# GNN residual layernorm: all sixteen row groups run through one uniform loop, with a three-slot ring, a piecewise last load and the PSUM evacuation shared between engines

A Trainium2 kernel in raw Bass, reviewed for correctness before it was run.

## The reference

~~~python
import numpy as np
import jax
import jax.numpy as jnp
def _softmax(x, axis=-1):
    return jax.nn.softmax(x, axis=axis)
def _gelu(x):
    return jax.nn.gelu(x, approximate=True)
def _silu(x):
    return jax.nn.silu(x)
def _sigmoid(x):
    return jax.nn.sigmoid(x)
def _layernorm(x, axis=-1, eps=1e-05):
    m = jnp.mean(x, axis=axis, keepdims=True)
    v = jnp.var(x, axis=axis, keepdims=True)
    return (x - m) / jnp.sqrt(v + eps)
def _scatter_add(tgt, idx, src, axis=0):
    return tgt.at[idx].add(src)
def _segment_sum(src, seg, n):
    return jax.ops.segment_sum(src, seg, n)
kernel_name = 'mk_adj_resnorm_d1_adj_r2_59a106'
def setup_inputs(seed: int=0):
    np.random.seed(seed)
    _w = jnp.asarray
    def _rec_inputs():
        import jax
        import jax.numpy as jnp
        _gk = jax.random.key(seed)
        x = -0.000929 + 1 * jax.random.normal(jax.random.fold_in(_gk, 1), (8192, 64), jnp.float32)
        _a = jax.random.bernoulli(jax.random.fold_in(_gk, 2), 0.000488281, (8192, 8192))
        _a = jnp.logical_or(_a, jnp.swapaxes(_a, -1, -2))
        _a = jnp.logical_or(_a, jnp.eye(8192, dtype=bool))
        _af = _a.astype(jnp.float32)
        _af = _af * jax.random.uniform(jax.random.fold_in(_gk, 3), (8192, 8192), jnp.float32, 0.05, 6.10351e-05)
        adj = _af
        return (x, adj)
    x, adj = _rec_inputs()
    def _L0_gnn_setup():
        import jax, jax.numpy as jnp
        import numpy as np
        N, D = (8192, 64)
        key = jax.random.key(seed)
        k1, k2, k3, k4 = jax.random.split(key, 4)
        X = jax.random.normal(k1, (N, D), dtype=jnp.float32)
        A_hat = jax.random.uniform(k2, (N, N), dtype=jnp.float32) / N
        w = jax.random.uniform(k3, (N,), dtype=jnp.float32)
        W_agg = jax.random.normal(k4, (D, D), dtype=jnp.float32) * (1.0 / np.sqrt(D))
        return {'X': X, 'A_hat': A_hat, 'w': w, 'W_agg': W_agg}
    _L0_gnn_all = _L0_gnn_setup()
    _L0_gnn_in = {k: v for k, v in _L0_gnn_all.items() if k in ('w', 'W_agg')}
    del _L0_gnn_all
    return {'x': x, 'adj': adj, 'L0_gnn_w': _L0_gnn_in['w'], 'L0_gnn_W_agg': _L0_gnn_in['W_agg']}
def reference(x, adj, L0_gnn_w, L0_gnn_W_agg):
    import jax
    import jax.numpy as jnp
    def _L0_gnn_ref(X, A_hat, w, W_agg):
        import jax, jax.numpy as jnp
        import numpy as np
        N, D = (8192, 64)
        agg = A_hat @ (X @ W_agg)
        aggregated_term = w[:, None] * jax.nn.relu(agg)
        residual_term = (1.0 - w)[:, None] * X
        return aggregated_term + residual_term
    x = _layernorm(x + _L0_gnn_ref(x, adj, L0_gnn_w, L0_gnn_W_agg), axis=-1)
    return x
_drawn_inputs = setup_inputs
def setup_inputs(seed=0):
    import zlib
    import numpy as np
    out = dict(_drawn_inputs(seed))
    spreads = {}
    factors = {}
    for name, (base, spread) in spreads.items():
        noise = np.random.default_rng([zlib.crc32(name.encode()), seed]).standard_normal(out[name].shape)
        drawn = base * np.exp(spread * noise) if base else spread * noise
        out[name] = jnp.asarray(drawn.astype(out[name].dtype))
    for name, factor in factors.items():
        out[name] = (out[name] * factor).astype(out[name].dtype)
    return out
~~~

## The kernel before

This version passed the check below.

~~~python
import concourse.bass as bass
from concourse import mybir
from contextlib import ExitStack
P = 128
D = 64
EPS = 1e-5
HALVES = 1
MAIN_SLOTS = 4
MID_SLOTS = 3
LAST_SLOTS = 1
SUB = 64
MAIN_LOADS = (32, 32)
MID_LOADS = (16, 12, 12, 8, 8, 4, 2, 2)
LAST_LOADS = (10, 12, 12, 10, 7, 5, 4, 2, 2)
def gnn_residual_layernorm(nc, x, adj_main, adj_mid, adj_last, w, w_agg, out):
    fp32 = mybir.dt.float32
    ALU = mybir.AluOpType
    ACT = mybir.ActivationFunctionType
    AX = mybir.AxisListType
    T = x.shape[0] // P
    G = adj_main.shape[0]
    MID, LAST = G, G + 1
    MID_T0 = G * MAIN_SLOTS
    LAST_T0 = MID_T0 + MID_SLOTS
    COLS, MID_COLS = MAIN_SLOTS * P, MID_SLOTS * P
    C = len(MAIN_LOADS)
    SLOT = max(MAIN_LOADS) * COLS
    LAST_AT = T * MID_COLS
    assert SUB == T == sum(MAIN_LOADS) == sum(MID_LOADS) == sum(LAST_LOADS) and LAST_T0 + LAST_SLOTS == T
    assert LAST_AT + T * P <= C * SLOT and LAST_AT > (C - 1) * SLOT
    DVE_PRE = 2
    DVE_GROUP, VAR_STEP = 7, 6
    LAST_STEP0 = DVE_PRE + LAST * DVE_GROUP
    LAST_VAR_STEP = 4
    ctx = ExitStack()
    with ctx:
        def sb(name, shape):
            return ctx.enter_context(nc.sbuf_tensor(name, shape, fp32))
        def psum(name, shape):
            return ctx.enter_context(nc.psum_tensor(name, shape, fp32))
        def sem(name):
            return ctx.enter_context(nc.semaphore(name))
        ring = sb("ring", [P, C * SLOT])
        x_sb = sb("x_sb", [P, T, D])
        res = sb("res", [P, T, D])
        w_sb = sb("w_sb", [P, T])
        two_minus_w = sb("two_minus_w", [P, T])
        wagg2 = sb("wagg2", [P, D])
        eps = sb("eps", [P, 1])
        aggT = sb("aggT", [P, COLS])
        y = sb("y", [P, MAIN_SLOTS, D])
        sq = sb("sq", [P, MAIN_SLOTS, D])
        rowsum = sb("rowsum", [P, MAIN_SLOTS])
        varsum = sb("varsum", [P, MAIN_SLOTS])
        std = sb("std", [P, MAIN_SLOTS])
        rstd = sb("rstd", [P, MAIN_SLOTS])
        y_last = sb("y_last", [P, D])
        rstd_last = sb("rstd_last", [P, 1])
        std_last = sb("std_last", [P, 1])
        stats = sb("stats", [P, 6])
        mv = sb("mv", [P, 2])
        bank = psum("bank", [P, 8, 512])
        acc = bank[:, 0]
        mid_acc = bank[:, 1, 0:MID_COLS]
        last_acc = bank[:, 2, 0:P]
        rows_ps = bank[:, 3, 0:MAIN_SLOTS * D]
        mid_rows = bank[:, 4, 0:MID_SLOTS * D]
        last_rows = bank[:, 5, 0:D]
        loaded = [sem(f"loaded{c}") for c in range(C)]
        mid_loaded = [sem(f"mid_loaded{k}") for k in range(len(MID_LOADS))]
        last_loaded = [sem(f"last_loaded{k}") for k in range(len(LAST_LOADS))]
        slot_free = sem("slot_free")
        x_in, w_in, wagg_in = sem("x_in"), sem("w_in"), sem("wagg_in")
        eps_ready = sem("eps_ready")
        mid_done, last_done = sem("mid_done"), sem("last_done")
        agg_copied = sem("agg_copied")
        rows_done = sem("rows_done")
        dve_step = sem("dve_step")
        std_ready = sem("std_ready")
        out_ready = sem("out_ready")
        stored = sem("stored")
        out_rows = out.rearrange("(p t) d -> p t d", p=P)
        block = ctx.enter_context(nc.Block())
        @block.sync
        def _(sp):
            sp.dma_start(x_sb[:], x.rearrange("(p t) d -> p t d", p=P)).then_inc(x_in, 16)
            sp.dma_start(w_sb[:], w.rearrange("(p t) -> p t", p=P)).then_inc(w_in, 16)
            def main_load(c, load):
                j, n = sum(MAIN_LOADS[:c]), MAIN_LOADS[c]
                sp.dma_start(ring[:, c * SLOT:c * SLOT + n * COLS], load[:, :, j:j + n].rearrange("o q s n -> (o q) (s n)")
                             ).then_inc(loaded[c], 16)
            for c in range(C):
                main_load(c, adj_main[0:1, 0])
            with sp.Fori(1, G) as g:
                for c in range(C):
                    sp.wait_ge(slot_free, g * C + (c + 1 - C))
                    main_load(c, adj_main[bass.ds(g, 1), 0])
            j, freed = 0, 0
            for k, n in enumerate(MID_LOADS):
                while freed * SLOT < (j + n) * MID_COLS:
                    freed += 1
                    sp.wait_ge(slot_free, (G - 1) * C + freed)
                sp.dma_start(ring[:, j * MID_COLS:(j + n) * MID_COLS],
                             adj_mid[0, :, j:j + n].rearrange("q s n -> q (s n)")).then_inc(mid_loaded[k], 16)
                j += n
            sp.wait_ge(slot_free, G * C)
            j = 0
            for k, n in enumerate(LAST_LOADS):
                sp.dma_start(ring[:, LAST_AT + j * P:LAST_AT + (j + n) * P],
                             adj_last[:, j:j + n].rearrange("q s n -> q (s n)")).then_inc(last_loaded[k], 16)
                j += n
            sp.wait_ge(out_ready, LAST)
            sp.dma_start(out_rows[:, 0:LAST_T0], res[:, 0:LAST_T0]).then_inc(stored, 16)
        @block.gpsimd
        def _(pool):
            nc.gpsimd.memset(eps[:], EPS).then_inc(eps_ready, 1)
        @block.tensor
        def _(pe):
            pe.wait_ge(x_in, 16)
            pe.wait_ge(wagg_in, 32)
            def contract(into, at, cols, j0, n):
                for s in range(n):
                    j = j0 + s
                    last = nc.tensor.matmul(into[j % 2 * D:(j % 2 + 1) * D, 0:cols], x_sb[:, j],
                                            ring[:, at + s * cols:at + (s + 1) * cols], start=j < 2, stop=j >= T - 2)
                return last
            def turn_back(rows, n, copied):
                pe.wait_ge(agg_copied, copied)
                for i in range(n):
                    last = nc.tensor.matmul(rows[:, i * D:(i + 1) * D], aggT[:, i * P:(i + 1) * P], wagg2[:], start=True, stop=True)
                last.then_inc(rows_done, 1)
            with pe.Fori(0, G) as g:
                for c in range(C):
                    pe.wait_ge(loaded[c], g * 16 + 16)
                    contract(acc, c * SLOT, COLS, sum(MAIN_LOADS[:c]), MAIN_LOADS[c]).then_inc(slot_free, 1)
                pe.wait_ge(dve_step, g * DVE_GROUP + DVE_PRE)
                turn_back(rows_ps, MAIN_SLOTS, g + 1)
            j = 0
            for k, n in enumerate(MID_LOADS):
                pe.wait_ge(mid_loaded[k], 16)
                last = contract(mid_acc, j * MID_COLS, MID_COLS, j, n)
                j += n
            last.then_inc(mid_done, 1)
            turn_back(mid_rows, MID_SLOTS, MID + 1)
            j = 0
            for k, n in enumerate(LAST_LOADS):
                pe.wait_ge(last_loaded[k], 16)
                last = contract(last_acc, LAST_AT + j * P, P, j, n)
                j += n
            last.then_inc(last_done, 1)
            turn_back(last_rows, LAST_SLOTS, LAST + 1)
        @block.scalar
        def _(act):
            for h in range(2):
                act.dma_start(wagg2[h * D:(h + 1) * D, :], w_agg).then_inc(wagg_in, 16)
            nc.scalar.preload_act_table_set("sqrt_and_others")
            act.wait_ge(eps_ready, 1)
            def std_of(out_std, var, scale, var_step):
                act.wait_ge(dve_step, var_step)
                nc.scalar.activation(out_std, var, ACT.Sqrt, bias=eps[:, 0:1], scale=scale).then_inc(std_ready, 1)
            with act.Fori(0, G) as g:
                act.wait_ge(slot_free, g * C + C)
                nc.scalar.copy(aggT[:], acc).then_inc(agg_copied, 1)
                std_of(std[:], varsum[:], 1.0 / D, g * DVE_GROUP + (DVE_PRE + VAR_STEP))
                act.wait_ge(out_ready, g + 1)
            act.wait_ge(mid_done, 1)
            nc.scalar.copy(aggT[:, 0:MID_COLS], mid_acc).then_inc(agg_copied, 1)
            std_of(std[:, 0:MID_SLOTS], varsum[:, 0:MID_SLOTS], 1.0 / D, MID * DVE_GROUP + (DVE_PRE + VAR_STEP))
            act.wait_ge(last_done, 1)
            nc.scalar.copy(aggT[:, 0:P], last_acc).then_inc(agg_copied, 1)
            std_of(std_last[:], mv[:, 1:2], 1.0, LAST_STEP0 + LAST_VAR_STEP)
            act.wait_ge(out_ready, LAST + 1)
            act.dma_start(out_rows[:, LAST_T0:T], res[:, LAST_T0:T]).then_inc(stored, 16)
            act.wait_ge(stored, 2 * 16)
        @block.vector
        def _(dve):
            def step(instruction, count):
                instruction.then_inc(dve_step, 1)
                dve.wait_ge(dve_step, count)
            def over_row(v):
                return v.rearrange("p (n o) -> p n o", o=1).to_broadcast([P, v.shape[1], D])
            dve.wait_ge(w_in, 16)
            step(nc.vector.tensor_scalar(two_minus_w[:], w_sb[:], -1.0, 2.0, ALU.mult, ALU.add), 1)
            dve.wait_ge(x_in, 16)
            step(nc.vector.tensor_tensor(res[:], x_sb[:], over_row(two_minus_w[:]), ALU.mult), DVE_PRE)
            def normalise(g, t0, n, base):
                v, s, residual = y[:, 0:n], sq[:, 0:n], res[:, bass.ds(t0, n)]
                step(nc.vector.tensor_tensor(v, v, residual, ALU.add), base + 2)
                step(nc.vector.tensor_reduce(rowsum[:, 0:n], v, AX.X, ALU.add), base + 3)
                step(nc.vector.scalar_tensor_tensor(out=v, in0=over_row(rowsum[:, 0:n]), scalar=-1.0 / D, in1=v,
                                                    op0=ALU.mult, op1=ALU.add), base + 4)
                step(nc.vector.tensor_tensor(s, v, v, ALU.mult), base + 5)
                step(nc.vector.tensor_reduce(varsum[:, 0:n], s, AX.X, ALU.add), base + VAR_STEP)
                dve.wait_ge(std_ready, g + 1)
                step(nc.vector.reciprocal(rstd[:, 0:n], std[:, 0:n]), base + DVE_GROUP)
                nc.vector.tensor_tensor(residual, v, over_row(rstd[:, 0:n]), ALU.mult).then_inc(out_ready, 1)
            def weigh(rows, t0, n, base):
                step(nc.vector.scalar_tensor_tensor(out=y[:, 0:n], in0=rows.rearrange("p (n d) -> p n d", d=D), scalar=0.0,
                                                    in1=over_row(w_sb[:, bass.ds(t0, n)]), op0=ALU.max, op1=ALU.mult), base + 1)
            with dve.Fori(0, G) as g:
                base = g * DVE_GROUP + DVE_PRE
                dve.wait_ge(rows_done, g + 1)
                weigh(rows_ps, g * MAIN_SLOTS, MAIN_SLOTS, base)
                normalise(g, g * MAIN_SLOTS, MAIN_SLOTS, base)
            base = MID * DVE_GROUP + DVE_PRE
            dve.wait_ge(rows_done, MID + 1)
            weigh(mid_rows, MID_T0, MID_SLOTS, base)
            normalise(MID, MID_T0, MID_SLOTS, base)
            v, t = y_last[:], LAST_T0
            dve.wait_ge(rows_done, LAST + 1)
            step(nc.vector.tensor_scalar(v, last_rows, 0.0, w_sb[:, t:t + 1], ALU.max, ALU.mult), LAST_STEP0 + 1)
            step(nc.vector.tensor_tensor(v, v, res[:, t], ALU.add), LAST_STEP0 + 2)
            step(nc.vector.bn_stats(stats[:], v), LAST_STEP0 + 3)
            step(nc.vector.bn_aggr(mv[:], stats[:]), LAST_STEP0 + LAST_VAR_STEP)
            dve.wait_ge(std_ready, LAST + 1)
            step(nc.vector.reciprocal(rstd_last[:], std_last[:]), LAST_STEP0 + 5)
            nc.vector.tensor_scalar(res[:, t], v, mv[:, 0:1], rstd_last[:, 0:1], ALU.subtract, ALU.mult).then_inc(out_ready, 1)
def kernel(x, adj, L0_gnn_w, L0_gnn_W_agg):
    import numpy as np
    import concourse.bacc as bacc
    from concourse.bass_utils import run_bass_kernel_spmd
    n = x.shape[0]
    t = n // P
    c = t // SUB
    g = (t - MID_SLOTS - LAST_SLOTS) // MAIN_SLOTS
    mid_t0 = g * MAIN_SLOTS
    last_t0 = mid_t0 + MID_SLOTS
    a = np.asarray(adj).reshape(P, t, P, t)
    main = a[:, :mid_t0].reshape(P, g, MAIN_SLOTS // HALVES, HALVES, P, c, SUB).transpose(1, 5, 4, 6, 3, 2, 0)
    mid = a[:, mid_t0:last_t0].reshape(P, MID_SLOTS // HALVES, HALVES, P, c, SUB).transpose(4, 3, 5, 2, 1, 0)
    last = a[:, last_t0:].reshape(P, LAST_SLOTS // HALVES, HALVES, P, t).transpose(3, 4, 2, 1, 0)
    arrays = {
        "x_dram": np.ascontiguousarray(x),
        "adj_main_dram": np.ascontiguousarray(main).reshape(g, c, P, SUB, MAIN_SLOTS * P),
        "adj_mid_dram": np.ascontiguousarray(mid).reshape(c, P, SUB, MID_SLOTS * P),
        "adj_last_dram": np.ascontiguousarray(last).reshape(P, t, LAST_SLOTS * P),
        "w_dram": np.ascontiguousarray(L0_gnn_w),
        "w_agg_dram": np.ascontiguousarray(L0_gnn_W_agg),
    }
    nc = bacc.Bacc("TRN2", target_bir_lowering=False, num_devices=1)
    args = [nc.dram_tensor(name, v.shape, mybir.dt.from_np(v.dtype), kind="ExternalInput").ap() for name, v in arrays.items()]
    out = nc.dram_tensor("out_dram", x.shape, mybir.dt.float32, kind="ExternalOutput").ap()
    gnn_residual_layernorm(nc, *args, out)
    r = run_bass_kernel_spmd(nc, [arrays], core_ids=[0])
    return r.results[0]["out_dram"]
~~~

## The change

The adjacency ring becomes three slots of 22, 22 and 20 blocks. The last slot of the last group arrives in shrinking pieces, so that the tensor engine can start on each piece as it lands. The copy of the accumulated product out of PSUM is split between ScalarE and VectorE, two tiles each, to shorten the step between the contraction and the `wagg2` matmuls.

~~~diff
--- before.py
+++ after.py
@@ -5,34 +5,30 @@
 D = 64
 EPS = 1e-5
 HALVES = 1
 MAIN_SLOTS = 4
-MID_SLOTS = 3
-LAST_SLOTS = 1
+MID_SLOTS = 4
+LAST_SLOTS = 4
 SUB = 64
-MAIN_LOADS = (32, 32)
-MID_LOADS = (16, 12, 12, 8, 8, 4, 2, 2)
-LAST_LOADS = (10, 12, 12, 10, 7, 5, 4, 2, 2)
+LOADS = (22, 22, 20)
+LAST_PIECES = (8, 4, 4, 2, 1, 1)
 def gnn_residual_layernorm(nc, x, adj_main, adj_mid, adj_last, w, w_agg, out):
     fp32 = mybir.dt.float32
     ALU = mybir.AluOpType
     ACT = mybir.ActivationFunctionType
     AX = mybir.AxisListType
     T = x.shape[0] // P
-    G = adj_main.shape[0]
-    MID, LAST = G, G + 1
-    MID_T0 = G * MAIN_SLOTS
-    LAST_T0 = MID_T0 + MID_SLOTS
-    COLS, MID_COLS = MAIN_SLOTS * P, MID_SLOTS * P
-    C = len(MAIN_LOADS)
-    SLOT = max(MAIN_LOADS) * COLS
-    LAST_AT = T * MID_COLS
-    assert SUB == T == sum(MAIN_LOADS) == sum(MID_LOADS) == sum(LAST_LOADS) and LAST_T0 + LAST_SLOTS == T
-    assert LAST_AT + T * P <= C * SLOT and LAST_AT > (C - 1) * SLOT
+    MAIN = adj_main.shape[0]
+    G = MAIN + 2
+    LAST_T0 = T - LAST_SLOTS
+    COLS = MAIN_SLOTS * P
+    C = len(LOADS)
+    SLOT = max(LOADS) * COLS
+    ACT_TILES = 2
+    assert SUB == T == sum(LOADS) and sum(LAST_PIECES) == LOADS[-1] and G * MAIN_SLOTS == T == 64
+    assert MID_SLOTS == LAST_SLOTS == MAIN_SLOTS
     DVE_PRE = 2
     DVE_GROUP, VAR_STEP = 7, 6
-    LAST_STEP0 = DVE_PRE + LAST * DVE_GROUP
-    LAST_VAR_STEP = 4
     ctx = ExitStack()
     with ctx:
         def sb(name, shape):
             return ctx.enter_context(nc.sbuf_tensor(name, shape, fp32))
@@ -45,36 +41,25 @@
         res = sb("res", [P, T, D])
         w_sb = sb("w_sb", [P, T])
         two_minus_w = sb("two_minus_w", [P, T])
         wagg2 = sb("wagg2", [P, D])
-        eps = sb("eps", [P, 1])
+        eps, one = sb("eps", [P, 1]), sb("one", [P, 1])
         aggT = sb("aggT", [P, COLS])
         y = sb("y", [P, MAIN_SLOTS, D])
         sq = sb("sq", [P, MAIN_SLOTS, D])
         rowsum = sb("rowsum", [P, MAIN_SLOTS])
         varsum = sb("varsum", [P, MAIN_SLOTS])
         std = sb("std", [P, MAIN_SLOTS])
         rstd = sb("rstd", [P, MAIN_SLOTS])
-        y_last = sb("y_last", [P, D])
-        rstd_last = sb("rstd_last", [P, 1])
-        std_last = sb("std_last", [P, 1])
-        stats = sb("stats", [P, 6])
-        mv = sb("mv", [P, 2])
         bank = psum("bank", [P, 8, 512])
         acc = bank[:, 0]
-        mid_acc = bank[:, 1, 0:MID_COLS]
-        last_acc = bank[:, 2, 0:P]
-        rows_ps = bank[:, 3, 0:MAIN_SLOTS * D]
-        mid_rows = bank[:, 4, 0:MID_SLOTS * D]
-        last_rows = bank[:, 5, 0:D]
+        rows_ps = bank[:, 1, 0:MAIN_SLOTS * D]
         loaded = [sem(f"loaded{c}") for c in range(C)]
-        mid_loaded = [sem(f"mid_loaded{k}") for k in range(len(MID_LOADS))]
-        last_loaded = [sem(f"last_loaded{k}") for k in range(len(LAST_LOADS))]
+        piece_loaded = [sem(f"piece_loaded{k}") for k in range(1, len(LAST_PIECES))]
         slot_free = sem("slot_free")
         x_in, w_in, wagg_in = sem("x_in"), sem("w_in"), sem("wagg_in")
         eps_ready = sem("eps_ready")
-        mid_done, last_done = sem("mid_done"), sem("last_done")
-        agg_copied = sem("agg_copied")
+        act_copied, dve_copied = sem("act_copied"), sem("dve_copied")
         rows_done = sem("rows_done")
         dve_step = sem("dve_step")
         std_ready = sem("std_ready")
         out_ready = sem("out_ready")
@@ -84,93 +69,81 @@
         @block.sync
         def _(sp):
             sp.dma_start(x_sb[:], x.rearrange("(p t) d -> p t d", p=P)).then_inc(x_in, 16)
             sp.dma_start(w_sb[:], w.rearrange("(p t) -> p t", p=P)).then_inc(w_in, 16)
-            def main_load(c, load):
-                j, n = sum(MAIN_LOADS[:c]), MAIN_LOADS[c]
-                sp.dma_start(ring[:, c * SLOT:c * SLOT + n * COLS], load[:, :, j:j + n].rearrange("o q s n -> (o q) (s n)")
+            def load(c, group):
+                j, n = sum(LOADS[:c]), LOADS[c]
+                sp.dma_start(ring[:, c * SLOT:c * SLOT + n * COLS], group[:, :, j:j + n].rearrange("o q s n -> (o q) (s n)")
                              ).then_inc(loaded[c], 16)
             for c in range(C):
-                main_load(c, adj_main[0:1, 0])
-            with sp.Fori(1, G) as g:
+                load(c, adj_main[0:1, 0])
+            with sp.Fori(1, MAIN) as g:
                 for c in range(C):
                     sp.wait_ge(slot_free, g * C + (c + 1 - C))
-                    main_load(c, adj_main[bass.ds(g, 1), 0])
-            j, freed = 0, 0
-            for k, n in enumerate(MID_LOADS):
-                while freed * SLOT < (j + n) * MID_COLS:
-                    freed += 1
-                    sp.wait_ge(slot_free, (G - 1) * C + freed)
-                sp.dma_start(ring[:, j * MID_COLS:(j + n) * MID_COLS],
-                             adj_mid[0, :, j:j + n].rearrange("q s n -> q (s n)")).then_inc(mid_loaded[k], 16)
-                j += n
-            sp.wait_ge(slot_free, G * C)
-            j = 0
-            for k, n in enumerate(LAST_LOADS):
-                sp.dma_start(ring[:, LAST_AT + j * P:LAST_AT + (j + n) * P],
-                             adj_last[:, j:j + n].rearrange("q s n -> q (s n)")).then_inc(last_loaded[k], 16)
-                j += n
-            sp.wait_ge(out_ready, LAST)
+                    load(c, adj_main[bass.ds(g, 1), 0])
+            for c in range(C):
+                sp.wait_ge(slot_free, MAIN * C + (c + 1 - C))
+                load(c, adj_mid[0:1])
+            last = adj_last.rearrange("(o q) s n -> o q s n", o=1)
+            for c in range(C - 1):
+                sp.wait_ge(slot_free, (MAIN + 1) * C + (c + 1 - C))
+                load(c, last)
+            sp.wait_ge(slot_free, (MAIN + 1) * C)
+            j, at = sum(LOADS[:-1]), (C - 1) * SLOT
+            for k, n in enumerate(LAST_PIECES):
+                sp.dma_start(ring[:, at:at + n * COLS], adj_last[:, j:j + n].rearrange("q s n -> q (s n)")
+                             ).then_inc(piece_loaded[k - 1] if k else loaded[C - 1], 16)
+                j, at = j + n, at + n * COLS
+            sp.wait_ge(out_ready, G - 1)
             sp.dma_start(out_rows[:, 0:LAST_T0], res[:, 0:LAST_T0]).then_inc(stored, 16)
         @block.gpsimd
         def _(pool):
             nc.gpsimd.memset(eps[:], EPS).then_inc(eps_ready, 1)
+            for piece in piece_loaded:
+                nc.gpsimd.memset(one[:], 1.0).then_inc(piece, 1)
         @block.tensor
         def _(pe):
-            pe.wait_ge(x_in, 16)
-            pe.wait_ge(wagg_in, 32)
-            def contract(into, at, cols, j0, n):
+            def contract(at, j0, n):
                 for s in range(n):
                     j = j0 + s
-                    last = nc.tensor.matmul(into[j % 2 * D:(j % 2 + 1) * D, 0:cols], x_sb[:, j],
-                                            ring[:, at + s * cols:at + (s + 1) * cols], start=j < 2, stop=j >= T - 2)
+                    last = nc.tensor.matmul(acc[j % 2 * D:(j % 2 + 1) * D], x_sb[:, j],
+                                            ring[:, at + s * COLS:at + (s + 1) * COLS], start=j < 2, stop=j >= T - 2)
                 return last
-            def turn_back(rows, n, copied):
-                pe.wait_ge(agg_copied, copied)
-                for i in range(n):
-                    last = nc.tensor.matmul(rows[:, i * D:(i + 1) * D], aggT[:, i * P:(i + 1) * P], wagg2[:], start=True, stop=True)
+            with pe.Fori(0, G) as g:
+                pe.wait_ge(x_in, 16)
+                pe.wait_ge(wagg_in, 32)
+                for c in range(C - 1):
+                    pe.wait_ge(loaded[c], g * 16 + 16)
+                    contract(c * SLOT, sum(LOADS[:c]), LOADS[c]).then_inc(slot_free, 1)
+                pe.wait_ge(loaded[C - 1], g * 16 + 16)
+                j, at = sum(LOADS[:-1]), (C - 1) * SLOT
+                for k, n in enumerate(LAST_PIECES):
+                    if k:
+                        pe.wait_ge(piece_loaded[k - 1], (g + 1) // G * 16 + 1)
+                    last = contract(at, j, n)
+                    j, at = j + n, at + n * COLS
+                last.then_inc(slot_free, 1)
+                pe.wait_ge(dve_step, g * DVE_GROUP + DVE_PRE)
+                for i in range(MAIN_SLOTS):
+                    if i < ACT_TILES:
+                        pe.wait_ge(act_copied, g * ACT_TILES + (i + 1))
+                    else:
+                        pe.wait_ge(dve_copied, g * (MAIN_SLOTS - ACT_TILES) + (i + 1 - ACT_TILES))
+                    last = nc.tensor.matmul(rows_ps[:, i * D:(i + 1) * D], aggT[:, i * P:(i + 1) * P], wagg2[:], start=True, stop=True)
                 last.then_inc(rows_done, 1)
-            with pe.Fori(0, G) as g:
-                for c in range(C):
-                    pe.wait_ge(loaded[c], g * 16 + 16)
-                    contract(acc, c * SLOT, COLS, sum(MAIN_LOADS[:c]), MAIN_LOADS[c]).then_inc(slot_free, 1)
-                pe.wait_ge(dve_step, g * DVE_GROUP + DVE_PRE)
-                turn_back(rows_ps, MAIN_SLOTS, g + 1)
-            j = 0
-            for k, n in enumerate(MID_LOADS):
-                pe.wait_ge(mid_loaded[k], 16)
-                last = contract(mid_acc, j * MID_COLS, MID_COLS, j, n)
-                j += n
-            last.then_inc(mid_done, 1)
-            turn_back(mid_rows, MID_SLOTS, MID + 1)
-            j = 0
-            for k, n in enumerate(LAST_LOADS):
-                pe.wait_ge(last_loaded[k], 16)
-                last = contract(last_acc, LAST_AT + j * P, P, j, n)
-                j += n
-            last.then_inc(last_done, 1)
-            turn_back(last_rows, LAST_SLOTS, LAST + 1)
         @block.scalar
         def _(act):
             for h in range(2):
                 act.dma_start(wagg2[h * D:(h + 1) * D, :], w_agg).then_inc(wagg_in, 16)
             nc.scalar.preload_act_table_set("sqrt_and_others")
             act.wait_ge(eps_ready, 1)
-            def std_of(out_std, var, scale, var_step):
-                act.wait_ge(dve_step, var_step)
-                nc.scalar.activation(out_std, var, ACT.Sqrt, bias=eps[:, 0:1], scale=scale).then_inc(std_ready, 1)
             with act.Fori(0, G) as g:
                 act.wait_ge(slot_free, g * C + C)
-                nc.scalar.copy(aggT[:], acc).then_inc(agg_copied, 1)
-                std_of(std[:], varsum[:], 1.0 / D, g * DVE_GROUP + (DVE_PRE + VAR_STEP))
+                for i in range(ACT_TILES):
+                    nc.scalar.copy(aggT[:, i * P:(i + 1) * P], acc[:, i * P:(i + 1) * P]).then_inc(act_copied, 1)
+                act.wait_ge(dve_step, g * DVE_GROUP + (DVE_PRE + VAR_STEP))
+                nc.scalar.activation(std[:], varsum[:], ACT.Sqrt, bias=eps[:, 0:1], scale=1.0 / D).then_inc(std_ready, 1)
                 act.wait_ge(out_ready, g + 1)
-            act.wait_ge(mid_done, 1)
-            nc.scalar.copy(aggT[:, 0:MID_COLS], mid_acc).then_inc(agg_copied, 1)
-            std_of(std[:, 0:MID_SLOTS], varsum[:, 0:MID_SLOTS], 1.0 / D, MID * DVE_GROUP + (DVE_PRE + VAR_STEP))
-            act.wait_ge(last_done, 1)
-            nc.scalar.copy(aggT[:, 0:P], last_acc).then_inc(agg_copied, 1)
-            std_of(std_last[:], mv[:, 1:2], 1.0, LAST_STEP0 + LAST_VAR_STEP)
-            act.wait_ge(out_ready, LAST + 1)
             act.dma_start(out_rows[:, LAST_T0:T], res[:, LAST_T0:T]).then_inc(stored, 16)
             act.wait_ge(stored, 2 * 16)
         @block.vector
         def _(dve):
@@ -182,40 +155,27 @@
             dve.wait_ge(w_in, 16)
             step(nc.vector.tensor_scalar(two_minus_w[:], w_sb[:], -1.0, 2.0, ALU.mult, ALU.add), 1)
             dve.wait_ge(x_in, 16)
             step(nc.vector.tensor_tensor(res[:], x_sb[:], over_row(two_minus_w[:]), ALU.mult), DVE_PRE)
-            def normalise(g, t0, n, base):
-                v, s, residual = y[:, 0:n], sq[:, 0:n], res[:, bass.ds(t0, n)]
-                step(nc.vector.tensor_tensor(v, v, residual, ALU.add), base + 2)
-                step(nc.vector.tensor_reduce(rowsum[:, 0:n], v, AX.X, ALU.add), base + 3)
-                step(nc.vector.scalar_tensor_tensor(out=v, in0=over_row(rowsum[:, 0:n]), scalar=-1.0 / D, in1=v,
-                                                    op0=ALU.mult, op1=ALU.add), base + 4)
-                step(nc.vector.tensor_tensor(s, v, v, ALU.mult), base + 5)
-                step(nc.vector.tensor_reduce(varsum[:, 0:n], s, AX.X, ALU.add), base + VAR_STEP)
-                dve.wait_ge(std_ready, g + 1)
-                step(nc.vector.reciprocal(rstd[:, 0:n], std[:, 0:n]), base + DVE_GROUP)
-                nc.vector.tensor_tensor(residual, v, over_row(rstd[:, 0:n]), ALU.mult).then_inc(out_ready, 1)
-            def weigh(rows, t0, n, base):
-                step(nc.vector.scalar_tensor_tensor(out=y[:, 0:n], in0=rows.rearrange("p (n d) -> p n d", d=D), scalar=0.0,
-                                                    in1=over_row(w_sb[:, bass.ds(t0, n)]), op0=ALU.max, op1=ALU.mult), base + 1)
             with dve.Fori(0, G) as g:
                 base = g * DVE_GROUP + DVE_PRE
+                residual = res[:, bass.ds(g * MAIN_SLOTS, MAIN_SLOTS)]
+                dve.wait_ge(slot_free, g * C + C)
+                for i in range(ACT_TILES, MAIN_SLOTS):
+                    nc.vector.tensor_copy(aggT[:, i * P:(i + 1) * P], acc[:, i * P:(i + 1) * P]).then_inc(dve_copied, 1)
                 dve.wait_ge(rows_done, g + 1)
-                weigh(rows_ps, g * MAIN_SLOTS, MAIN_SLOTS, base)
-                normalise(g, g * MAIN_SLOTS, MAIN_SLOTS, base)
-            base = MID * DVE_GROUP + DVE_PRE
-            dve.wait_ge(rows_done, MID + 1)
-            weigh(mid_rows, MID_T0, MID_SLOTS, base)
-            normalise(MID, MID_T0, MID_SLOTS, base)
-            v, t = y_last[:], LAST_T0
-            dve.wait_ge(rows_done, LAST + 1)
-            step(nc.vector.tensor_scalar(v, last_rows, 0.0, w_sb[:, t:t + 1], ALU.max, ALU.mult), LAST_STEP0 + 1)
-            step(nc.vector.tensor_tensor(v, v, res[:, t], ALU.add), LAST_STEP0 + 2)
-            step(nc.vector.bn_stats(stats[:], v), LAST_STEP0 + 3)
-            step(nc.vector.bn_aggr(mv[:], stats[:]), LAST_STEP0 + LAST_VAR_STEP)
-            dve.wait_ge(std_ready, LAST + 1)
-            step(nc.vector.reciprocal(rstd_last[:], std_last[:]), LAST_STEP0 + 5)
-            nc.vector.tensor_scalar(res[:, t], v, mv[:, 0:1], rstd_last[:, 0:1], ALU.subtract, ALU.mult).then_inc(out_ready, 1)
+                step(nc.vector.scalar_tensor_tensor(out=y[:], in0=rows_ps.rearrange("p (n d) -> p n d", d=D), scalar=0.0,
+                                                    in1=over_row(w_sb[:, bass.ds(g * MAIN_SLOTS, MAIN_SLOTS)]),
+                                                    op0=ALU.max, op1=ALU.mult), base + 1)
+                step(nc.vector.tensor_tensor(y[:], y[:], residual, ALU.add), base + 2)
+                step(nc.vector.tensor_reduce(rowsum[:], y[:], AX.X, ALU.add), base + 3)
+                step(nc.vector.scalar_tensor_tensor(out=y[:], in0=over_row(rowsum[:]), scalar=-1.0 / D, in1=y[:],
+                                                    op0=ALU.mult, op1=ALU.add), base + 4)
+                step(nc.vector.tensor_tensor(sq[:], y[:], y[:], ALU.mult), base + 5)
+                step(nc.vector.tensor_reduce(varsum[:], sq[:], AX.X, ALU.add), base + VAR_STEP)
+                dve.wait_ge(std_ready, g + 1)
+                step(nc.vector.reciprocal(rstd[:], std[:]), base + DVE_GROUP)
+                nc.vector.tensor_tensor(residual, y[:], over_row(rstd[:]), ALU.mult).then_inc(out_ready, 1)
 def kernel(x, adj, L0_gnn_w, L0_gnn_W_agg):
     import numpy as np
     import concourse.bacc as bacc
     from concourse.bass_utils import run_bass_kernel_spmd
~~~

## The check

The check is the build for the chip, then a run in the instruction-level simulator with its race detector on. The run must end, and the outputs must be finite and agree with the reference within bounds. The ways it can end:

A. it passes
B. a data race: two accesses to the same memory (SBUF, PSUM or DRAM) that nothing orders, a PSUM bank conflict among them
C. a semaphore race: a wait that different increments can meet, or an increment or clear that is not ordered with a wait and can change what the wait sees
D. deadlock or hang: instructions wait on each other for ever, whether the build finds the cycle, the simulator stops, or the run times out
E. NaN or inf turns up in an output or on the way
F. wrong values: finite, but they differ from the reference by more than the check allows
G. a read of memory that was never written or still holds another tile's data, or an access out of bounds
H. the build refuses the kernel: no space, an operand or instruction that the hardware rules do not allow, or a check of the builder such as low-precision accumulation
I. the chip stops the program with an error

## The review, before the run

Sizes: T = 64, MAIN = 14, G = 16, C = 3, COLS = 512, SLOT = 11264. The ring takes 132 KiB per partition. With `x_sb`, `res` and the small tiles the total is about 169 KiB, which fits. About 20 semaphores are used.

**Ring and `slot_free`.** PE adds three per trip.
- Main loads wait for 3g + c - 2. For g = 1, c = 0 that is 1, when slot 0 has been consumed.
- The mid load waits for 40 + c, and group 13 chunk 0 gives 40.
- The last load waits for 43 and 44, then 45 before the pieces.
- Each wait names exactly the previous use of its slot. Safe.

**`loaded[c]`.** Each receives 16 DMAs, 256 in all; the first piece supplies the sixteenth for c = 2. Reuse is gated by `slot_free`, so no two DMAs are in flight on one semaphore. Safe.

**`piece_loaded`.**
- Pool adds 1 and the final DMA adds 16.
- PE waits for `(g + 1) // G * 16 + 1`, which is 1 for g = 0..14 and 17 for g = 15.
- The DMA is issued after `slot_free` reaches 45, hence after PE's trip-14 wait, so only the memset can meet the wait for 1.
- The counts are right. Mixing a compute increment with a DMA on one semaphore departs from the usual dedicated-semaphore rule, and `//` on a loop value is new here, so a little risk remains.
- Piece offsets 8, 4, 4, 2, 1, 1 match on SP and PE.

**`one`.** Five Pool memsets write the same tile with no wait between them. The values are identical and never read. A detector that asks for a semaphore between same-engine writes could object.

**`acc` (bank 0).**
- PE writes all 512 columns. ScalarE then reads columns 0–255 and VectorE reads 256–511.
- PE's next contraction comes after `act_copied` 2g+2 and `dve_copied` 2g+2, so PE against the readers is ordered.
- The two readers are not ordered with each other. ScalarE starts on `act.wait_ge(slot_free, g * C + C)` and VectorE on `dve.wait_ge(slot_free, g * C + C)`: the same semaphore and the same value.
- Both then run two [128, 128] copies over every partition of one 2 KiB bank. No semaphore runs from either copy to the other before PE collects both.
- The Trainium skill's "PSUM — Partial Sum Buffer" page says that any two different engines on one bank and quadrant at once collide, ScalarE read against VectorE read and disjoint columns included.
- The earlier version read `acc` from ScalarE alone. This place deserves the least trust. The open question is whether the detector counts two reads.

**`rows_ps` (bank 1).** PE writes after `dve_step` reaches 7g + 2, which covers all of the previous group's steps. VectorE reads after `rows_done`. Safe.

**`aggT`.** VectorE's overwrite follows its own `rows_done` wait of the previous trip. ScalarE's follows `out_ready` g. Safe.

**`y`, `rstd`, `std`, `varsum`.** The next write of `y` follows `rows_done`, which follows `act_copied`, which follows `act.wait_ge(out_ready, g + 1)`. `std` and `varsum` are ordered by `dve_step` and `std_ready`. There are seven steps per trip, base+1 to base+7. Safe.

**Outputs.** SP stores tiles 0–59 after `out_ready` 15. ScalarE stores 60–63 after 16. Both are waited on through `stored` 32.

**Deadlock.** In trip 0, contraction gives `slot_free` 3. Both copies run, `rows_done` rises, VectorE reaches step 8, Sqrt runs, and `out_ready` closes the trip. No cycle.

**Layout and numerics.** With four slots, host arrays are (14,1,128,64,512), (1,128,64,512) and (128,64,512), matching the slices. `start=j < 2` opens each 64-partition half once, on separate quadrants. The normalisation is the path that served the main groups.

Chances: A 36%, B 52%, C 4%, D 1%, E 0%, F 1%, G 1%, H 4%, I 1%.

Forecast: B

## The result

The version failed with a data race.

~~~text
RaceCondition: Single-core race (core 0)
WRITE(one) without proper synchronization with prior op WRITE(one) which is Pool instruction #6, but this WRITE is only synchronized with Pool instructions through #4.
Prior Instruction I-110 :  PL Memset out=[dt.float32@one_set:[[1, 128], [1, 1]]] mode=Const constant=1065353216  update:S[piece_loaded1]++1
Current Instruction I-111 :  PL Memset out=[dt.float32@one_set:[[1, 128], [1, 1]]] mode=Const constant=1065353216  update:S[piece_loaded2]++1
~~~

## The repair

A later version passed the same check. Against the failing version:

~~~diff
--- before.py
+++ after.py
@@ -23,7 +23,6 @@
     COLS = MAIN_SLOTS * P
     C = len(LOADS)
     SLOT = max(LOADS) * COLS
-    ACT_TILES = 2
     assert SUB == T == sum(LOADS) and sum(LAST_PIECES) == LOADS[-1] and G * MAIN_SLOTS == T == 64
     assert MID_SLOTS == LAST_SLOTS == MAIN_SLOTS
     DVE_PRE = 2
@@ -42,7 +41,7 @@
         w_sb = sb("w_sb", [P, T])
         two_minus_w = sb("two_minus_w", [P, T])
         wagg2 = sb("wagg2", [P, D])
-        eps, one = sb("eps", [P, 1]), sb("one", [P, 1])
+        eps, ones = sb("eps", [P, 1]), sb("ones", [P, len(LAST_PIECES) - 1])
         aggT = sb("aggT", [P, COLS])
         y = sb("y", [P, MAIN_SLOTS, D])
         sq = sb("sq", [P, MAIN_SLOTS, D])
@@ -58,7 +57,7 @@
         slot_free = sem("slot_free")
         x_in, w_in, wagg_in = sem("x_in"), sem("w_in"), sem("wagg_in")
         eps_ready = sem("eps_ready")
-        act_copied, dve_copied = sem("act_copied"), sem("dve_copied")
+        agg_copied = sem("agg_copied")
         rows_done = sem("rows_done")
         dve_step = sem("dve_step")
         std_ready = sem("std_ready")
@@ -98,8 +97,8 @@
         @block.gpsimd
         def _(pool):
             nc.gpsimd.memset(eps[:], EPS).then_inc(eps_ready, 1)
-            for piece in piece_loaded:
-                nc.gpsimd.memset(one[:], 1.0).then_inc(piece, 1)
+            for k, piece in enumerate(piece_loaded):
+                nc.gpsimd.memset(ones[:, k:k + 1], 1.0).then_inc(piece, 1)
         @block.tensor
         def _(pe):
             def contract(at, j0, n):
@@ -124,10 +123,7 @@
                 last.then_inc(slot_free, 1)
                 pe.wait_ge(dve_step, g * DVE_GROUP + DVE_PRE)
                 for i in range(MAIN_SLOTS):
-                    if i < ACT_TILES:
-                        pe.wait_ge(act_copied, g * ACT_TILES + (i + 1))
-                    else:
-                        pe.wait_ge(dve_copied, g * (MAIN_SLOTS - ACT_TILES) + (i + 1 - ACT_TILES))
+                    pe.wait_ge(agg_copied, g * MAIN_SLOTS + (i + 1))
                     last = nc.tensor.matmul(rows_ps[:, i * D:(i + 1) * D], aggT[:, i * P:(i + 1) * P], wagg2[:], start=True, stop=True)
                 last.then_inc(rows_done, 1)
         @block.scalar
@@ -138,8 +134,8 @@
             act.wait_ge(eps_ready, 1)
             with act.Fori(0, G) as g:
                 act.wait_ge(slot_free, g * C + C)
-                for i in range(ACT_TILES):
-                    nc.scalar.copy(aggT[:, i * P:(i + 1) * P], acc[:, i * P:(i + 1) * P]).then_inc(act_copied, 1)
+                for i in range(MAIN_SLOTS):
+                    nc.scalar.copy(aggT[:, i * P:(i + 1) * P], acc[:, i * P:(i + 1) * P]).then_inc(agg_copied, 1)
                 act.wait_ge(dve_step, g * DVE_GROUP + (DVE_PRE + VAR_STEP))
                 nc.scalar.activation(std[:], varsum[:], ACT.Sqrt, bias=eps[:, 0:1], scale=1.0 / D).then_inc(std_ready, 1)
                 act.wait_ge(out_ready, g + 1)
@@ -159,9 +155,6 @@
             with dve.Fori(0, G) as g:
                 base = g * DVE_GROUP + DVE_PRE
                 residual = res[:, bass.ds(g * MAIN_SLOTS, MAIN_SLOTS)]
-                dve.wait_ge(slot_free, g * C + C)
-                for i in range(ACT_TILES, MAIN_SLOTS):
-                    nc.vector.tensor_copy(aggT[:, i * P:(i + 1) * P], acc[:, i * P:(i + 1) * P]).then_inc(dve_copied, 1)
                 dve.wait_ge(rows_done, g + 1)
                 step(nc.vector.scalar_tensor_tensor(out=y[:], in0=rows_ps.rearrange("p (n d) -> p n d", d=D), scalar=0.0,
                                                     in1=over_row(w_sb[:, bass.ds(g * MAIN_SLOTS, MAIN_SLOTS)]),
~~~

## Which parts matter

Each of these was run through the same check:

- the repair without its part at lines 26 to 26 (from `ACT_TILES = 2`) of the failing version: passed the check

## Why

The fault is in the Pool block:

`for piece in piece_loaded:`
`nc.gpsimd.memset(one[:], 1.0).then_inc(piece, 1)`

`LAST_PIECES` has six entries, so `piece_loaded` holds five semaphores, `piece_loaded1` to `piece_loaded5`. The loop therefore issues five memsets, and all of them write the whole of the single-column tile `one`. Their purpose is the increment: each semaphore needs a count of 1 so that PE's wait for `(g + 1) // G * 16 + 1` can pass on trips 0 to 14.

Each memset raises a different semaphore, and the Pool block has no wait at all. The only waiter on these semaphores is PE. Nothing therefore tells Pool that one memset has finished before the next one writes the same bytes.

The message names this pair. The prior instruction I-110 raises `S[piece_loaded1]`, so it is the first memset of the loop. The current one, I-111, raises `S[piece_loaded2]`, so it is the second. Both write `one_set` over 128 partitions and one column, with constant 1065353216, the bit pattern of fp32 1.0. The prior write is Pool instruction #6, and the tool credits the current write with synchronization only through #4. Program order on one engine did not count as ordering. Equal values did not excuse the pair, nor did the absence of any reader.

Three lines of the repair remove this. `eps, ones = sb("eps", [P, 1]), sb("ones", [P, len(LAST_PIECES) - 1])` makes five columns, the loop becomes `for k, piece in enumerate(piece_loaded):`, and `nc.gpsimd.memset(ones[:, k:k + 1], 1.0).then_inc(piece, 1)` gives each memset its own column. No byte of `ones` is written twice, so no pair of these memsets is left to order. This removes the conflict itself rather than silencing the check, and each semaphore still receives its 1.

The rest of the repair does not touch `one`. It puts all four PSUM copies on ScalarE, merges `act_copied` and `dve_copied` into `agg_copied` with waits `g * MAIN_SLOTS + (i + 1)`, and drops VectorE's wait on `slot_free` and its copies. None of that concerns the reported pair. Deleting `ACT_TILES = 2` is idle: the repair passed with that line left in.

The evidence does not settle whether the shared evacuation would have failed the check on its own. In the failing version ScalarE and VectorE both read `acc`, in one bank, after the same wait on `slot_free`, with nothing between them. The report names only the memsets, and Pool issues those without waiting, whereas the copies need a whole contraction first. No run shown has `ones` with the split copies, nor `one` with the copies on ScalarE alone. The numbering behind #4 and #6 is not shown either.

## On a chip

The reported race should do no harm on a chip: by the code all five memsets write 1.0, nothing reads `one`, and PE uses only the semaphore counts, so here only the checker objects. The split reads of `acc` are another matter: the Trainium skill's "PSUM — Partial Sum Buffer" page says a ScalarE read and a VectorE read of one bank and quadrant at the same time raise a collision error and mostly return wrong data. No run above shows whether they would overlap in this kernel.

## The review in hindsight

The letter was right, but the weight behind it lay elsewhere. The review found the failing place: "Five Pool memsets write the same tile with no wait between them", and added that a detector "that asks for a semaphore between same-engine writes could object". That is exactly the reported pair. It also noted, correctly, "The values are identical and never read". It left the objection open and named the two readers of `acc` as the place deserving least trust.

The gap is the question left open. Identical values and a missing reader bear on harm, not on whether two accesses are ordered. The code already pointed to the stricter reading. VectorE's `step` helper follows each instruction given to it with `dve.wait_ge(dve_step, count)`, a wait by an engine on its own increment, and the earlier Pool block had only one memset, so the question had never arisen there. Comparing the Pool loop with `step` would have given it more weight: five writes to the same tile and no wait.

The suspicion about `acc` is neither confirmed nor refuted, because the repair removed the split in the same edit and no run separates the two.

## What to carry to other kernels

When an instruction is added only for its semaphore increment, check its dummy output like any other buffer: several such writes to the same bytes on one engine other than PE, with neither a wait nor an explicit drain between them, are a pair for this check to report. The race detector here reported two same-engine writes of the same constant to a tile that nobody reads. Here disjoint columns of an SBUF tile removed the reported conflict without adding a wait; for two engines on one PSUM bank and quadrant, disjoint columns are no such remedy. When a repair changes two suspicious places at once, a passing run does not show that both were faults.
